# A change to a kernel

A Trainium2 kernel in raw Bass. Each change is traced through the code before it is run; then its result is given, and at the end why.

## The reference

~~~python
import numpy as np
import jax
import jax.numpy as jnp
def _softmax(x, axis=-1):
    return jax.nn.softmax(x, axis=axis)
def _gelu(x):
    return jax.nn.gelu(x, approximate=True)
def _silu(x):
    return jax.nn.silu(x)
def _sigmoid(x):
    return jax.nn.sigmoid(x)
def _layernorm(x, axis=-1, eps=1e-05):
    m = jnp.mean(x, axis=axis, keepdims=True)
    v = jnp.var(x, axis=axis, keepdims=True)
    return (x - m) / jnp.sqrt(v + eps)
def _scatter_add(tgt, idx, src, axis=0):
    return tgt.at[idx].add(src)
def _segment_sum(src, seg, n):
    return jax.ops.segment_sum(src, seg, n)
kernel_name = 'mk_adaln_d1_jaxref_r8_694864'
def setup_inputs(seed: int=0):
    np.random.seed(seed)
    _w = jnp.asarray
    def _L0_attn_setup():
        import jax, jax.numpy as jnp
        import numpy as np
        HIDDEN = 256
        NUM_HEADS = 16
        HEAD_DIM = HIDDEN // NUM_HEADS
        key = jax.random.key(seed)
        ks = jax.random.split(key, 5)
        B, S, H = (2, 256, HIDDEN)
        qkv_bound = float(np.sqrt(6.0 / (H + 3 * H)))
        out_bound = float(np.sqrt(6.0 / (H + H)))
        return {'x': jax.random.normal(ks[0], (B, S, H), dtype=jnp.float32), 'W_qkv': jax.random.uniform(ks[1], (3 * H, H), minval=-qkv_bound, maxval=qkv_bound, dtype=jnp.float32), 'b_qkv': jnp.zeros((3 * H,), dtype=jnp.float32), 'W_out': jax.random.uniform(ks[2], (H, H), minval=-out_bound, maxval=out_bound, dtype=jnp.float32), 'b_out': jnp.zeros((H,), dtype=jnp.float32)}
    _L0_attn_in = _L0_attn_setup()
    def _L0_ffn_setup():
        import jax, jax.numpy as jnp
        import numpy as np
        H = 256
        I = 176
        E = 16
        G = 4
        TOPK_GROUP = 2
        K = 4
        SI = 2 * I
        SCALE = 1.0
        NORM = True
        B, S = (4, 64)
        def _swiglu(h):
            g, u = jnp.split(h, 2, axis=-1)
            return jax.nn.silu(g) * u
        def _combine_weights(xt, gate_w):
            T = xt.shape[0]
            scores = jax.nn.softmax(xt @ gate_w.T, axis=-1)
            group_scores = scores.reshape(T, G, E // G).max(axis=-1)
            _, gidx = jax.lax.top_k(group_scores, TOPK_GROUP)
            gmask = jnp.zeros((T, G), bool).at[jnp.arange(T)[:, None], gidx].set(True)
            emask = jnp.repeat(gmask, E // G, axis=1)
            masked = jnp.where(emask, scores, 0.0)
            w, eidx = jax.lax.top_k(masked, K)
            if NORM:
                w = w / (w.sum(-1, keepdims=True) + 1e-20)
            w = w * SCALE
            return jnp.zeros((T, E), xt.dtype).at[jnp.arange(T)[:, None], eidx].add(w)
        key = jax.random.key(seed)
        ks = jax.random.split(key, 6)
        sc = lambda fan_in: 1.0 / np.sqrt(fan_in)
        return {'x': jax.random.normal(ks[0], (B, S, H), jnp.float32), 'gate_w': jax.random.normal(ks[1], (E, H), jnp.float32) * sc(H), 'expert_up_w': jax.random.normal(ks[2], (E, 2 * I, H), jnp.float32) * sc(H), 'expert_down_w': jax.random.normal(ks[3], (E, H, I), jnp.float32) * sc(I), 'shared_up_w': jax.random.normal(ks[4], (2 * SI, H), jnp.float32) * sc(H), 'shared_down_w': jax.random.normal(ks[5], (H, SI), jnp.float32) * sc(SI)}
    _L0_ffn_in = _L0_ffn_setup()
    _L0_c = _w((lambda *s: np.random.randn(*s).astype(np.float32) * 0.05)(2, 256))
    _L0_wmod = _w((lambda *s: np.random.randn(*s).astype(np.float32) * 0.05)(256, 6 * 256) * 256 ** (-0.5))
    _d = {'L0_attn_x': _L0_attn_in['x'], 'L0_attn_W_qkv': _L0_attn_in['W_qkv'], 'L0_attn_b_qkv': _L0_attn_in['b_qkv'], 'L0_attn_W_out': _L0_attn_in['W_out'], 'L0_attn_b_out': _L0_attn_in['b_out'], 'L0_ffn_gate_w': _L0_ffn_in['gate_w'], 'L0_ffn_expert_up_w': _L0_ffn_in['expert_up_w'], 'L0_ffn_expert_down_w': _L0_ffn_in['expert_down_w'], 'L0_ffn_shared_up_w': _L0_ffn_in['shared_up_w'], 'L0_ffn_shared_down_w': _L0_ffn_in['shared_down_w'], 'L0_c': _L0_c, 'L0_wmod': _L0_wmod}
    _x0 = _d['L0_attn_x']
    _d['L0_attn_x'] = jax.random.normal(jax.random.fold_in(jax.random.key(seed), 1), (2, 1024, 256), dtype=_x0.dtype)
    del _x0
    return _d
def reference(L0_attn_x, L0_attn_W_qkv, L0_attn_b_qkv, L0_attn_W_out, L0_attn_b_out, L0_ffn_gate_w, L0_ffn_expert_up_w, L0_ffn_expert_down_w, L0_ffn_shared_up_w, L0_ffn_shared_down_w, L0_c, L0_wmod):
    def _L0_attn_ref(x, W_qkv, b_qkv, W_out, b_out):
        import jax, jax.numpy as jnp
        import numpy as np
        HIDDEN = 256
        NUM_HEADS = 16
        HEAD_DIM = HIDDEN // NUM_HEADS
        B, S, H = x.shape
        qkv = x @ W_qkv.T + b_qkv
        q, k, v = jnp.split(qkv, 3, axis=-1)
        def to_heads(t):
            return t.reshape(B, S, NUM_HEADS, HEAD_DIM).transpose(0, 2, 1, 3)
        q, k, v = (to_heads(q), to_heads(k), to_heads(v))
        scale = HEAD_DIM ** (-0.5)
        scores = jnp.einsum('bnqd,bnkd->bnqk', q, k) * scale
        causal = jnp.triu(jnp.ones((S, S), dtype=bool), k=1)
        scores = jnp.where(causal, -jnp.inf, scores)
        attn = jax.nn.softmax(scores, axis=-1)
        out = jnp.einsum('bnqk,bnkd->bnqd', attn, v)
        out = out.transpose(0, 2, 1, 3).reshape(B, S, H)
        return out @ W_out.T + b_out
    def _L0_ffn_ref(x, gate_w, expert_up_w, expert_down_w, shared_up_w, shared_down_w):
        import jax, jax.numpy as jnp
        import numpy as np
        H = 256
        I = 176
        E = 16
        G = 4
        TOPK_GROUP = 2
        K = 4
        SI = 2 * I
        SCALE = 1.0
        NORM = True
        B, S = (4, 64)
        def _swiglu(h):
            g, u = jnp.split(h, 2, axis=-1)
            return jax.nn.silu(g) * u
        def _combine_weights(xt, gate_w):
            T = xt.shape[0]
            scores = jax.nn.softmax(xt @ gate_w.T, axis=-1)
            group_scores = scores.reshape(T, G, E // G).max(axis=-1)
            _, gidx = jax.lax.top_k(group_scores, TOPK_GROUP)
            gmask = jnp.zeros((T, G), bool).at[jnp.arange(T)[:, None], gidx].set(True)
            emask = jnp.repeat(gmask, E // G, axis=1)
            masked = jnp.where(emask, scores, 0.0)
            w, eidx = jax.lax.top_k(masked, K)
            if NORM:
                w = w / (w.sum(-1, keepdims=True) + 1e-20)
            w = w * SCALE
            return jnp.zeros((T, E), xt.dtype).at[jnp.arange(T)[:, None], eidx].add(w)
        Bq, Sq, _ = x.shape
        xt = x.reshape(-1, H)
        cw = _combine_weights(xt, gate_w)
        out = jnp.zeros_like(xt)
        for e in range(E):
            a = _swiglu(xt @ expert_up_w[e].T)
            out = out + cw[:, e:e + 1] * (a @ expert_down_w[e].T)
        out = out + _swiglu(xt @ shared_up_w.T) @ shared_down_w.T
        return out.reshape(Bq, Sq, H)
    x = L0_attn_x
    mod = (_silu(L0_c) @ L0_wmod).reshape(L0_c.shape[0], 6, 1, -1)
    sa, ca, ga, sb, cb, gb = (mod[:, 0], mod[:, 1], mod[:, 2], mod[:, 3], mod[:, 4], mod[:, 5])
    ga = (2 * (ga >= 0) - 1) * jnp.maximum(jnp.abs(ga), 0.25)
    gb = (2 * (gb >= 0) - 1) * jnp.maximum(jnp.abs(gb), 0.25)
    h = _layernorm(x, axis=-1) * (1 + ca) + sa
    x = x + ga * _L0_attn_ref(h, L0_attn_W_qkv, L0_attn_b_qkv, L0_attn_W_out, L0_attn_b_out)
    h = _layernorm(x, axis=-1) * (1 + cb) + sb
    x = x + gb * _L0_ffn_ref(h, L0_ffn_gate_w, L0_ffn_expert_up_w, L0_ffn_expert_down_w, L0_ffn_shared_up_w, L0_ffn_shared_down_w)
    return x
_drawn_inputs = setup_inputs
def setup_inputs(seed=0):
    import zlib
    import numpy as np
    out = dict(_drawn_inputs(seed))
    spreads = {'L0_attn_b_qkv': (0.0, 0.309), 'L0_attn_b_out': (0.0, 0.303)}
    factors = {'L0_attn_W_qkv': 2.676}
    for name, (base, spread) in spreads.items():
        noise = np.random.default_rng([zlib.crc32(name.encode()), seed]).standard_normal(out[name].shape)
        drawn = base * np.exp(spread * noise) if base else spread * noise
        out[name] = jnp.asarray(drawn.astype(out[name].dtype))
    for name, factor in factors.items():
        out[name] = (out[name] * factor).astype(out[name].dtype)
    return out
~~~

## The kernel

This version passes the check below. Parts that the changes do not touch are left out, as marked.

~~~python
from contextlib import ExitStack
import concourse.bass as bass
from concourse import mybir
F32 = mybir.dt.float32
F32R = mybir.dt.float32r
BF16 = mybir.dt.bfloat16
F16 = mybir.dt.float16
I32 = mybir.dt.int32
U32 = mybir.dt.uint32
ALU = mybir.AluOpType
ACT = mybir.ActivationFunctionType
AX = mybir.AxisListType
# ... lines 13 to 29 left out
NE, EI = 16, 176
# ... lines 31 to 36 left out
EW = 2 * HIW + H
RAW = HIW + H
NSH = 2
FEATS = [min(P, SI - f * P) for f in range(-(-SI // P))]
FC = len(FEATS)
SUP = 2 * SI
# ... lines 43 to 45 left out
NW = NSH + NE
# ... lines 47 to 49 left out
ROWW = H + META
STR = T + P
SPARE = NB - T * TOPK // P
XROWS = NE * STR + SPARE * P
# ... lines 54 to 89 left out
def interleave():
# ... lines 91 to 93 left out
    for p in range(HEADS):
# ... lines 95 to 103 left out
        if p % HG == PRODUCTS_AFTER:
# ... lines 105 to 113 left out
            order.append(("late", s))
# ... lines 115 to 158 left out
LATE_POOL = {
# ... lines 160 to 162 left out
    (5, 4): [("rows", 0, 0)], (5, 5): [("rows", 0, 1)], (5, 6): [("rows", 0, 2)], (5, 7): [("rows", 0, 3)],
    (6, 4): [("rows", 1, 0)], (6, 5): [("rows", 1, 1)], (6, 6): [("rows", 1, 2)], (6, 7): [("rows", 1, 3)],
# ... lines 165 to 180 left out
LATE_DVE = {
# ... lines 182 to 184 left out
    (7, 9): [("xl", 0), ("lo", 3)], (7, 10): [("rows", 2, t) for t in range(TPC)], (7, 11): [("lo", 4)],
}
POST_DVE = {
# ... lines 188 to 190 left out
    2.5: [("rows", 3, t) for t in range(TPC)] + [("route", 2, 26, 30)], 5: [("soft", 3), ("route", 3, 1, 24)], 5.5: [("xl", 2)],
# ... lines 192 to 202 left out
def bank_uses():
# ... lines 204 to 207 left out
    def work(piece, early):
# ... lines 209 to 211 left out
        book(piece, "t" if early else piece[2] if fixed is None else fixed)
    book(("max", 0, 0), "t")
    for n in range(NIT):
        for what, i in ORDER:
# ... lines 216 to 219 left out
            if what == "late":
# ... lines 221 to 236 left out
AHR = 5
GRING, YRING = 4, 4
# ... lines 239 to 247 left out
assert MIN_NEEDED % YRING == 0
# ... lines 249 to 257 left out
def program(nc, x, wqk, bqk, wv, bv, wout, bout, cT, wmod, wgate, wsh, wexp, qkd, modrows, hTd, xd, padd, zd, wd, out):
    with ExitStack() as ctx:
        def sem(name):
            return ctx.enter_context(nc.semaphore(name))
        class Area:
            def __init__(self, start, size):
                self.at, self.end = start, start + size
            def put(self, name, shape, dt):
                t = nc.alloc_sbuf_tensor_at(name, shape, dt, offset=self.at)
# ... lines 267 to 269 left out
                self.at += -(-size // 32) * 32
                assert self.at <= self.end, (name, self.at - self.end)
                return t
        KEEP, ROWSZ, ATT, OUTSZ, EARLY = 18560, 7168, 110592, 28672, 47872
        BASE = 16512
        keep = Area(BASE, KEEP)
        X = keep.put("X", [P, NT, H], F32)
        cS = keep.put("cS", [P, KH, B], F32)
        cE = keep.put("cE", [P, 3, KH, B], F32)
        modT = keep.put("modT", [P, 4, B], F32)
        ident = keep.put("ident", [P, P], F32)
        identb = keep.put("identb", [P, P], BF16)
        mask = keep.put("mask", [P, P], BF16)
        mxA = keep.put("mxA", [P, KT, HG], F32)
        mxB = keep.put("mxB", [P, TPC, HG], F32)
        mr = keep.put("mr", [P, HG, TPC], F32)
        MP = keep.put("MP", [P, 3, HG, TPC], BF16)
        MT = [keep.put(f"MT{i}", [3 * HG * TPC, P], BF16) for i in range(2)]
        R = keep.put("R", [P, TPC, HG], F32)
        tick = keep.put("tick", [P, NMASK], F32)
        rows = Area(BASE + KEEP, ROWSZ)
        Wo = rows.put("Wo", [P, KH, H], F32)
        Bo = rows.put("Bo", [P, H], F32)
        gate = rows.put("gate", [P, B, H], F32)
        gbias = rows.put("gbias", [P, B, H], F32)
        rows = Area(BASE + KEEP, ROWSZ)
        Hx0 = rows.put("Hx0", [P, TPC, ROWW], F32)
        TQ = rows.put("TQ", [P, NT, TOPK], F32)
        EBR = rows.put("EBR", [P, NB], F32)
        dg = rows.put("dg", [P, 2, NB + 1], F16)
        YIX = rows.put("YIX", [P, NB], U32)
        W4 = rows.put("W4", [P, NT, TOPK], F32)
        RK = rows.put("RK", [P, TPC, TOPK], F32)
        pos = rows.put("pos", [P, NT, TOPK], U32)
        prow = rows.put("prow", [P, NE], I32)
        ebt = rows.put("ebt", [1, NB + 1], I32)
        rbt = rows.put("rbt", [1, NB + 1], I32)
        ytmp = [rows.put(f"ytmp{i}", [P, TOPK], F32) for i in range(2)]
        att0 = BASE + KEEP + ROWSZ
        att = Area(att0, ATT)
        Vall = att.put("Vall", [P, NIT, KT, HG, 32], F32)
        Qs, Ks, Vst = {}, {}, {}
        for i in (2, 0, 1):
            Qs[i] = att.put(f"Qs{i}", [P, S // CH, HG, CH], BF16)
            Ks[i] = att.put(f"Ks{i}", [P, HG, S], BF16)
            Vst[i] = att.put(f"Vst{i}", [P, KT, HG * 32], F32)
        Pr = [att.put(f"Pr{i}", [P, 2, CH], F32) for i in range(4)]
        outs = Area(att0 + ATT, OUTSZ)
        AP = outs.put("AP", [P, 2, 3, 4, CH], BF16)
# ... lines 319 to 323 left out
        OT = [outs.put(f"OT{i}", [P, CH], F32) for i in range(2)]
        early0 = att0 + ATT + OUTSZ
        early = Area(early0, EARLY)
        hh = [early.put(f"hh{i}", [P, KH, CH], F32R) for i in range(2)]
        hl = [early.put(f"hl{i}", [P, KH, CH], F32R) for i in range(2)]
        Rq = [early.put(f"Rq{i}", [P, CH], F32) for i in range(2)]
        Wqkh, Wqkl = (early.put(n, [P, KH, 2 * H], F32R) for n in ("Wqkh", "Wqkl"))
        Wvh, Wvl = (early.put(n, [P, KH, H], F32R) for n in ("Wvh", "Wvl"))
        Wm = early.put("Wm", [P, KH, 6 * H], F32)
        Bqk = early.put("Bqk", [P, 4], F32)
        Bvb = early.put("Bvb", [P, KH, P], F32)
        Bvc = early.put("Bvc", [P, KH], F32)
        stats = early.put("stats", [P, NT, 6], F32)
        mv = early.put("mv", [P, NT, 2], F32)
        vare, rvar, rstd = (early.put(n, [P, NT], F32) for n in ("vare", "rvar", "rstd"))
# ... lines 339 to 344 left out
            "p (m b) -> p m b", b=B) for i in range(3)]
        MCT = raw[0:MCOL, KH * 3 * H + 4 * MCOL:KH * 3 * H + 4 * MCOL + P]
        xn = [Pr[i][:, :, :].rearrange("p a (t h) -> p (a t) h", h=H) for i in range(2)]
        Fq = [Pr[2 + m // 2][:, m % 2, :] for m in range(4)]
        W = nc.alloc_sbuf_tensor_at("W", [P, NW, EW], F32R, offset=att0)
        Wraw = [nc.alloc_sbuf_tensor_at(f"Wraw{k}", [P, RAW], F32, offset=att0 + (k * EW + HIW) * 4) for k in range(NW)]
        Wsh = W[:, 0:NSH, :].rearrange("p a n -> p (a n)")
        Wshraw = [nc.alloc_sbuf_tensor_at(f"Wshraw{i}", [P, SHALF], F32, offset=att0 + (SHW + i * SHALF) * 4) for i in range(NSH)]
        spare = Area(att0 + 61440, 45056)
        SX, XH = [None, None], [None, None]
        for i in range(2):
            SX[i] = spare.put(f"SX{i}", [P, KH, CH], F32)
            XH[i] = spare.put(f"XH{i}", [P, KH, CH], F32R)
        s_gate = [spare.put(f"s_gate{i}", [P, CH], F32) for i in range(2)]
        s_act = [spare.put(f"s_act{i}", [P, CH], F32) for i in range(2)]
        s_ah, s_al = [], []
        for i in range(AHR):
            s_ah.append(spare.put(f"s_ah{i}", [P, CH], F32R))
            s_al.append(spare.put(f"s_al{i}", [P, CH], F32R))
        under = Area(early0, att0 + NW * EW * 4 - early0)
        AT = under.put("AT", [P, KH, CH], F32)
        Wog = under.put("Wog", [P, B, KH, H], F32)
        hv = under.put("hv", [P, KH, CH], F32)
        SBr = under.put("SBr", [P, B, H], F32)
        CBr = under.put("CBr", [P, B, H], F32)
        Z = nc.alloc_sbuf_tensor_at("Z", [P, NT, TOPK, H], F32, offset=att0 + (NSH + 1) * EW * 4)
        assert (NSH + 1) * EW + NT * TOPK * H <= PLACE[NW - 1] * EW
        DG = nc.alloc_sbuf_tensor_at("DG", [P, 2 * len(PE_PAIRS), TOPK, P], F32, offset=att0)
        assert 2 * len(PE_PAIRS) * TOPK * P <= (NSH + 1) * EW and PLACE[NSH] == NSH
        late = Area(att0 + NW * EW * 4, early0 + EARLY - att0 - NW * EW * 4)
        PRE_AT = late.at
        SA, SH = [], []
        for i in range(2):
            SA.append(nc.alloc_sbuf_tensor_at(f"SA{i}", [P, RAW], F32, offset=PRE_AT + 2 * i * RAW * 4))
            SH.append(nc.alloc_sbuf_tensor_at(f"SH{i}", [P, RAW], F32R, offset=PRE_AT + (2 * i + 1) * RAW * 4))
        G = [late.put(f"G{i}", [P, ROWW], F32) for i in range(GRING)]
        xh = [late.put(f"xh{i}", [P, H], F32R) for i in range(2)]
        xl = [late.put(f"xl{i}", [P, H], F32R) for i in range(2)]
        sg = [late.put(f"sg{i}", [P, EI], F32) for i in range(2)]
        assert late.at <= PRE_AT + 2 * RAW * 4
        late.at = PRE_AT + 2 * RAW * 4
        ah = [late.put(f"ah{i}", [P, 2 * P], F32R) for i in range(2)]
        al = [late.put(f"al{i}", [P, 2 * P], F32R) for i in range(2)]
        Y0_AT = late.at
        Yall = late.put("Y", [P, YRING, H], F32)
        Y = [Yall[:, i, :] for i in range(YRING)]
        hot = late.put("hot", [P, TPC, TOPK, NE], F16)
        PROD = late.put("PROD", [P, NE * NE], F32)
        assert late.at <= PRE_AT + 4 * RAW * 4
        late.at = PRE_AT + 4 * RAW * 4
        lowincl = late.put("lowincl", [P, NE, NE], F32)
        estr = late.put("estr", [P, NE], F32)
        act_a = [late.put(f"act_a{i}", [P, 2 * P], F32) for i in range(2)]
        Dr = [late.put(f"Dr{i}", [P, H], F32R) for i in range(2)]
        GBr = late.put("GBr", [P, B, H], F32)
        Wg = late.put("Wg", [P, KH, NE], F32)
        iota16 = late.put("iota16", [P, NE], F32)
        part = late.put("part", [P, 1], F32)
        lowg = late.put("lowg", [P, NGR, NGR], F32)
        tri = rows.put("tri", [P, P], F16)
        ones = late.put("ones", [P, P], F16)
        stats2 = late.put("stats2", [P, TPC, 6], F32)
        mv2 = late.put("mv2", [P, TPC, 2], F32)
        rstd2 = late.put("rstd2", [P, TPC], F32)
        rvar2 = late.put("rvar2", [P, 2 * TPC], F32)
        rt = {name: late.put("rt_" + name, [P, TPC] + shape, F32) for name, shape in (
            ("max", []), ("sum", []), ("rec", []), ("logit", [NE]), ("exp", [NE]), ("kept", [NE]), ("group", [NGR]),
            ("ggt", [NGR, NGR]), ("geq", [NGR, NGR]), ("grank", [NGR]), ("gsel", [NGR]), ("val", [8]),
            ("wsum", []), ("weps", []), ("wrec", []))}
        top = late.put("top", [P, TPC, 8], U32)
        SEL = late.put("SEL", [P, NT, NE], F16)
        late1, late2 = (PROD[0:1, i * (NB + 1):(i + 1) * (NB + 1)] for i in range(2))
        nb1, nb2, nblk, ends, gap, cmp, cgap = (late.put(n, [P, NE], F32) for n in (
            "nb1", "nb2", "nblk", "ends", "gap", "cmp", "cgap"))
        zcount, zwait = nb1[0:1, 0:YRING], nb2[0:1, 0:YRING].bitcast(I32)
        ecol, eclip, rsum, rcol = (late.put(n, [P, 1], F32) for n in ("ecol", "eclip", "rsum", "rcol"))
        PADM = nc.alloc_sbuf_tensor_at("PADM", [P, NE + SPARE, META], F32, offset=Y0_AT)
        PADZ = nc.alloc_sbuf_tensor_at("PADZ", [P, H], F32, offset=Y0_AT + 1024)
        allb = [ctx.enter_context(nc.psum_tensor(f"bank{i}", [P, CH], F32))[:, :] for i in range(8)]
        mbank, ebank, pvb, tb = allb[0:RING], allb[RING:2 * RING], allb[6], allb[7]
        wbank = {"t": tb, 0: allb[0], 1: allb[1], 2: allb[6]}
        xbank, ubank, abank, ybank = allb[3], allb[4:6], allb[6], allb[7]
        s_up, s_out = (allb[4:6], allb[2:4]), allb[6:8]
        x_in = [sem(f"x_in{c}") for c in range(NC)]
        c_in = sem("c_in")
        mod_in = sem("mod_in")
        qk_in = sem("qk_in")
        v_in = sem("v_in")
        w_in = sem("w_in")
        ident_done = sem("ident_done")
        const_done = sem("const_done")
        negc_exp = sem("negc_exp")
        silu_c = sem("silu_c")
        mod_ps = sem("mod_ps")
        mod_read = sem("mod_read")
        modrow_step = sem("modrow_step")
        modrow_out = sem("modrow_out")
        modrow_in = sem("modrow_in")
        ln_step = sem("ln_step")
        rstd_done = sem("rstd_done")
        xn_ready = sem("xn_ready")
        xnT_ps = sem("xnT_ps")
        hT_ready = sem("hT_ready")
        hT_low = sem("hT_low")
        wsplit_hi = sem("wsplit_hi")
        wsplit_lo = sem("wsplit_lo")
        qk_ps = sem("qk_ps")
        qk_high = sem("qk_high")
        qk_read = sem("qk_read")
        parts_done = [sem(f"parts_done{i}") for i in range(B)]
        split_step = sem("split_step")
        rest_done = sem("rest_done")
        round_done = sem("round_done")
        parts_out = [sem(f"parts_out{i}") for i in range(2)]
        v_ps = sem("v_ps")
        v_read = sem("v_read")
        staged_v = [sem(f"staged_v{i}") for i in range(SLOTS)]
        staged = [sem(f"staged{i}") for i in range(SLOTS)]
        m_ps = sem("m_ps")
        m_red = sem("m_red")
        mp_step = sem("mp_step")
        mpT_ps = sem("mpT_ps")
        aug_in = [[sem(f"aug_in{i}_{h}") for h in range(2)] for i in range(SLOTS)]
        e_ps = sem("e_ps")
        exp_done = sem("exp_done")
        masked = sem("masked")
        pv_done = sem("pv_done")
        ot_ready = sem("ot_ready")
        oT_ps = sem("oT_ps")
        rec_done = sem("rec_done")
        bank_read = {"t": sem("t_read"), 0: sem("w0_read"), 1: sem("w1_read"), 2: sem("w2_read")}
        xb_ready = sem("xb_ready")
        xg_ready = sem("xg_ready")
        wog_done = sem("wog_done")
        fconst = sem("fconst")
        wg_in = sem("wg_in")
        aT_ps = sem("aT_ps")
        y1_ps = sem("y1_ps")
        ln2_step = sem("ln2_step")
        rstd2_done = sem("rstd2_done")
        h_step = sem("h_step")
        h_rows = sem("h_rows")
        hT_out = x_in
        x2T_ps = sem("x2T_ps")
        logit_ps = sem("logit_ps")
        rexp_done = sem("rexp_done")
        route_step = sem("route_step")
        px_ps = sem("px_ps")
        cnt_ps = sem("cnt_ps")
        tot_step = sem("tot_step")
        tab_ps = sem("tab_ps")
        tab_ready = sem("tab_ready")
        prow_ready = sem("prow_ready")
        pad_made = sem("pad_made")
        pad_kept = sem("pad_kept")
        pad_out = sem("pad_out")
        meta = sem("meta")
        xs_out = [sem(f"xs_out{c}") for c in range(NC)]
        yix_step = sem("yix_step")
        w_raw = [sem(f"landed{i}") for i in range(NW)]
        z_in = w_raw[0:NT]
        w_hi = sem("w_hi")
        w_tail = sem("w_tail")
        w_dt = sem("w_dt")
        w_lo = sem("w_lo")
        pads = sem("pads")
# ... lines 511 to 532 left out
        y_sc = [sem(f"y_sc{i}") for i in range(YRING)]
# ... lines 534 to 576 left out
        def pad_experts(queue, which, lo, hi):
            queue.wait_ge(prow_ready, 1)
            queue.wait_ge(pad_kept, 16 * 4)
            _, first = nc.values_load_multi_w_load_instructions(
                prow[0:1, lo:hi], engines=(which,), min_val=0, max_val=NE * STR - P,
                skip_runtime_bounds_check_because="an expert's stretch has room for every token and the rows behind")
# ... lines 583 to 621 left out
        def _(sp):
# ... lines 623 to 673 left out
            def keep_pads():
# ... lines 675 to 679 left out
                spare = xd[NE * STR:XROWS, :].rearrange("(e p) w -> p e w", p=P)
                sp.dma_start(spare[:, :, 0:H], zeros.broadcast_to([P, SPARE, H])).then_inc(pad_kept, 16)
                sp.dma_start(spare[:, :, H:ROWW], PADM[:, NE:NE + SPARE, :]).then_inc(pad_kept, 16)
# ... lines 683 to 724 left out
            def body(n, at, first, last):
# ... lines 726 to 766 left out
                slot = at(0)[0]
# ... lines 768 to 795 left out
            def load_block(b):
# ... lines 797 to 816 left out
                sp.dma_start(G[b % GRING][:, :], xd.rearrange("(n p) w -> n p w", p=P)[bass.ds(where[b], 1)].rearrange(
# ... lines 818 to 837 left out
            sends = [sp.value_load(zwait[:, i:i + 1], min_val=16 * (MIN_NEEDED // YRING), max_val=16 * -(-NB // YRING))
                     for i in range(YRING)]
            for i in range(YRING):
                sp.wait_ge(y_sc[i], sends[i])
# ... lines 842 to 852 left out
            for i in range(YRING):
                sp.wait_ge(y_sc[i], 16 * len(range(i, NB, YRING)))
            sp.wait_ge(out_done, 16 * (NT // 2 + 1))
        @block.gpsimd
        def _(pool):
# ... lines 858 to 946 left out
            def root(c):
                pool.wait_ge(ln2_step, LN2_STEPS * (c + 1))
                if c == 0:
                    nc.gpsimd.memset(rvar2[:, TPC:2 * TPC], -0.5)
                nc.gpsimd.tensor_scalar(rvar2[:, 0:TPC], mv2[:, :, 1], EPS, None, ALU.add).then_inc(rstd2_done, 1)
                pool.wait_ge(rstd2_done, 2 * c + 1)
                nc.gpsimd.tensor_tensor(rstd2[:, :], rvar2[:, 0:TPC], rvar2[:, TPC:2 * TPC], ALU.pow).then_inc(rstd2_done, 1)
            def make_rows(c, t):
                n, b = c * TPC + t, c // (S // CH)
                rows_waits(pool, c, t)
                nc.gpsimd.tensor_scalar(chosen(c)[:, t, 0:H], X[:, n, :], mv2[:, t, 0:1], rstd2[:, t:t + 1],
                                        ALU.subtract, ALU.mult).then_inc(h_step, 1)
                pool.wait_ge(h_step, 2 * n + 1)
                nc.gpsimd.tensor_tensor(chosen(c)[:, t, 0:H], chosen(c)[:, t, 0:H], CBr[:, b, :], ALU.mult).then_inc(h_step, 1)
                pool.wait_ge(h_step, 2 * n + 2)
                nc.gpsimd.tensor_tensor(chosen(c)[:, t, 0:H], chosen(c)[:, t, 0:H], SBr[:, b, :], ALU.add).then_inc(h_rows, 1)
            def send_rows(c, lo, hi):
                if lo == 0:
                    pool.wait_ge(h_rows, TPC * (c + 1))
                    nc.gpsimd.tensor_copy(chosen(c)[:, :, H + TOPK:ROWW], TQ[:, c * TPC:(c + 1) * TPC, :]).then_inc(meta, 1)
                    pool.wait_ge(route_step, c * ROUTE_STEPS + POS_DONE)
                    pool.wait_ge(meta, c + 1)
                for i in range(lo, hi):
                    t, j = i // TOPK, i % TOPK
                    nc.gpsimd.indirect_dma_start(
                        out=xd, out_offset=bass.IndirectOffsetOnAxis(ap=pos[:, c * TPC + t, j:j + 1], axis=0),
                        in_=chosen(c)[:, t, :], in_offset=None).then_inc(xs_out[c], 16)
            def split_item(k):
                a, h = SA[(k - PRE) % 2], SH[(k - PRE) % 2]
                n = HIW // 4
                pool.wait_ge(w_raw[k], RAW_IN)
                for i in range(4):
                    nc.gpsimd.tensor_copy(h[:, i * n:(i + 1) * n], a[:, i * n:(i + 1) * n])
                nc.gpsimd.tensor_copy(h[:, HIW:RAW], a[:, HIW:RAW]).then_inc(w_raw[k], 1)
                pool.wait_ge(w_raw[k], HIGH_MADE)
                nc.gpsimd.tensor_tensor(h[P // 2:P, HIW:RAW], a[P // 2:P, HIW:RAW], h[P // 2:P, HIW:RAW].bitcast(F32),
                                        ALU.subtract).then_inc(w_raw[k], 1)
                pool.wait_ge(w_raw[k], TAIL_MADE)
                for i in range(4):
                    cols = slice(i * n, (i + 1) * n)
                    ins = nc.gpsimd.tensor_tensor(a[:, cols].bitcast(F32R), a[:, cols], h[:, cols].bitcast(F32), ALU.subtract)
                ins.then_inc(w_raw[k], 1)
            def work(piece):
                what = piece[0]
                if what == "setup":
                    setup()
                if what == "bias":
                    add_bias(piece[1])
                if what == "const":
                    constants()
                if what == "root":
                    root(piece[1])
                if what == "rows":
                    make_rows(piece[1], piece[2])
                if what == "send":
                    send_rows(piece[1], piece[2], piece[3])
                if what == "pads":
                    make_pads()
            def body(n, at, first, last):
                if n == -1:
                    return
                for s in range(NS):
                    if on_diagonal(s):
                        for pair in range(HG // 2):
                            k = masked_before(s) + pair
                            pool.wait_ge(exp_done, n * (EXP * HEADS) + EXP * (HG * s + 2 * pair + 2))
                            nc.gpsimd.tensor_tensor(tick[:, k:k + 1], ident[:, 0:1], ident[:, 0:1], ALU.mult)
                            v = Pr[(2 * s + pair) % 4][:, :, 0:P]
                            nc.gpsimd.affine_select(out=v, in_=v, compare_op=ALU.is_ge, fill=0.0, base=0,
                                                    pattern=[[0, 2], [1, P]], channel_multiplier=-1).then_inc(masked, 1)
                    for piece in LATE_POOL.get((n, s), ()):
                        work(piece)
                    for k in PRE_POOL.get((n, s), ()):
                        split_item(k)
            attention(body)
            for s in range(-1, SN):
                for piece in POST_POOL.get(s, ()):
                    work(piece)
            def scatter_block(b):
                pool.wait_ge(y_read, b + 1)
                pool.wait_ge(yix_step, 2 * b + 2)
                nc.gpsimd.indirect_dma_start(
                    out=zd, out_offset=bass.IndirectOffsetOnAxis(ap=YIX[:, b:b + 1], axis=0),
                    in_=Y[b % YRING], in_offset=None).then_inc(y_sc[b % YRING], 16)
            for s in range(NB + 2):
                if s >= 2:
                    scatter_block(s - 2)
        @block.scalar
        def _(act):
            act.wait_ge(c_in, 16)
            nc.scalar.activation(cE[:, 0], cS[:, :, :], ACT.Exp, scale=-1.0).then_inc(negc_exp, 1)
            def root_first(c):
                act.wait_ge(ln_step, LN_STEPS * (c + 1))
                cols = slice(c * TPC, (c + 1) * TPC)
                nc.scalar.activation(rstd[:, cols], rvar[:, cols], ACT.Sqrt).then_inc(rstd_done, 1)
            root_first(0)
            act.wait_ge(qk_in, 32)
            nc.scalar.activation(Wqkh[:, :, :], Wqk, ACT.Copy).then_inc(wsplit_hi, 1)
            def hT_evict(c, k):
                b = c // (S // CH)
                n = KH * c + k
                act.wait_ge(xnT_ps, n + 1)
                if n == 0:
                    act.wait_ge(mod_read, 2)
                if c:
                    act.wait_ge(hT_low, n - KH + 1)
                if c == NC - 1 and k == 0:
                    act.wait_ge(hT_ready, 2 * KH * c + 2)
                if c < NC - 1:
                    nc.scalar.activation(OT[k][:, :], allb[k], ACT.Identity,
                                         scale=modT[:, 2 + k, b:b + 1], bias=modT[:, k, b:b + 1]).then_inc(hT_ready, 1)
                if c >= 2:
                    act.wait_ge(v_ps, 2 * (c - 1))
                nc.scalar.activation(hh[c % 2][:, k, :], allb[k], ACT.Identity,
                                     scale=modT[:, 2 + k, b:b + 1], bias=modT[:, k, b:b + 1]).then_inc(hT_ready, 1)
            def round_tile(c, i):
                dst, src = PT[c % 2][:, part_at(M_ORDER[i], 1), M_ORDER[i], :], Rq[i % 2][:, :]
                if c < S // CH:
                    act.wait_ge(split_step, 4 * c + i + 1)
                    nc.scalar.activation(dst, src, ACT.Copy).then_inc(qk_high, 1)
                else:
                    act.wait_ge(rest_done, 4 * (c - S // CH) + i + 1)
                    nc.scalar.activation(dst, src, ACT.Copy).then_inc(round_done, 1)
            def copy_values(c, v):
                act.wait_ge(v_ps, 2 * c + v + 1)
                if c == 0 and v == 0:
                    act.wait_ge(const_done, ONES_MADE)
                b, kt = c // (S // CH), (c % (S // CH)) * TPC + 2 * v
                for u in range(2):
                    ins = nc.scalar.activation(
                        Vall[:, b * NG:(b + 1) * NG, kt + u, :, 0:HD],
                        allb[6 + v][:, u * H:(u + 1) * H].rearrange("p (g j d) -> p g j d", g=NG, j=HG), ACT.Copy)
                ins.then_inc(v_read, 1)
            hT_evict(0, 0)
            hT_evict(0, 1)
            root_first(1)
            act.wait_ge(v_in, 32)
            nc.scalar.activation(Wvh[:, :, :], Wv, ACT.Copy).then_inc(wsplit_hi, 1)
            for c in range(NC):
                for i, m in enumerate(M_ORDER):
                    n = 4 * c + i
                    bank = allb[QK_RING + n % QK_RING]
                    act.wait_ge(qk_ps, n + 1)
                    if c >= 2:
                        if c > 2:
                            act.wait_ge(parts_done[1], 4 * (c - 3) + i + 1)
                        nc.scalar.activation(Fq[m], bank, ACT.Identity, bias=Bqk[:, m:m + 1]).then_inc(qk_read, 1)
                        act.wait_ge(parts_out[c % 2], 16 * 4 * PART_DMAS)
                        nc.scalar.activation(PT[c % 2][:, part_at(m, 0), m, :], bank, ACT.Identity,
                                             bias=Bqk[:, m:m + 1]).then_inc(qk_read, 1)
                    else:
                        nc.scalar.activation(PT[c % 2][:, part_at(m, 0), m, :], bank, ACT.Identity,
                                             bias=Bqk[:, m:m + 1]).then_inc(qk_high, 1)
                    if i == 1 and c == NC - 2:
                        hT_evict(c + 1, 1)
                        hT_evict(c + 1, 0)
                    if i:
                        round_tile(c, i - 1)
                    elif c > 2:
                        round_tile(c - 1, 3)
                    if i == 3 and c < S // CH:
                        round_tile(c, i)
                    if i == c + 2 and c + 2 < NC:
                        root_first(c + 2)
                        if c + 2 == NC - 1:
                            act.wait_ge(silu_c, 3)
                            nc.scalar.activation(cE[:, 0], cE[:, 2], ACT.Exp, scale=-1.0)
# ... lines 1114 to 1169 left out
            def body(n, at, first, last):
# ... lines 1171 to 1231 left out
            def copy_block(u):
                act.wait_ge(y_ps, u + 1)
                if u >= YRING:
                    act.wait_ge(y_sc[u % YRING], 16 * (u // YRING))
                elif u % 2 == 0:
                    act.wait_ge(x_add, 2 * NC - 1 + u // 2)
                nc.scalar.activation(Y[u % YRING], ybank[:, 0:H], ACT.Copy).then_inc(y_read, 1)
# ... lines 1239 to 1266 left out
        def _(dve):
# ... lines 1268 to 1454 left out
            def route(c, lo, hi):
# ... lines 1456 to 1493 left out
                with nc.allow_low_precision(reason="ones and zeros, at most one of them a one"):
# ... lines 1495 to 1543 left out
            def count_sends():
                ts = nc.vector.tensor_scalar
                ts(zcount, iota16[0:1, 0:YRING], ends[0:1, NE - 1:NE], None, ALU.subtract).then_inc(tot_step, 1)
                dve.wait_ge(tot_step, TOT_STEPS + 1)
                ts(zcount, zcount, -1.0 / YRING, (YRING - 1.0) / (2 * YRING), ALU.mult, ALU.add).then_inc(tot_step, 1)
# ... lines 1549 to 1574 left out
            def work(piece):
# ... lines 1576 to 1582 left out
                if what == "rows":
# ... lines 1584 to 1600 left out
            def body(n, at, first, last):
# ... lines 1602 to 1622 left out
                if last:
                    max_copy(n, 1, at(-1))
# ... lines 1625 to 1632 left out
                for what, i in ORDER:
# ... lines 1634 to 1639 left out
                    if what == "max" and i == 1:
                        max_copy(n, 1, None if n == 0 else at(-1))
                    if what == "max" and i == 0:
                        max_copy(n + 1, 0, at(0))
# ... lines 1644 to 1677 left out
            def find_outputs(b):
                g, tmp = G[b % GRING], ytmp[b % 2]
# ... lines 1680 to 1684 left out
            for s in range(-1, SN):
# ... lines 1686 to 1691 left out
                if s >= 0 and S_ORDER[s][0] == "d" and not any(s in late for late in LATE_SUMS.values()):
# ... lines 1693 to 1751 left out
        def _(pe):
# ... lines 1753 to 1980 left out
            def body(n, at, first, last):
# ... lines 1982 to 1984 left out
                (slot, turn), (nxt, nxt_turn) = at(0), at(1)
# ... lines 1986 to 1990 left out
                for what, i in ORDER:
# ... lines 1992 to 1995 left out
                    if what == "products":
# ... lines 1997 to 2004 left out
                        elif n:
                            products(n - 1, at(-1)[0], NS - 1)
# ... lines 2007 to 2010 left out
                    if what == "late":
# ... lines 2012 to 2034 left out
            def down_parts(c, i, u, features):
                one = c == NC - 1
                tokens = slice((2 * i + u) * P, (2 * i + u + 1) * P)
                for f in features:
                    n, at, w = FEATS[f], (FC * c + f) % AHR, KH * SUP + f * H
                    for m, (a, first) in enumerate(((s_ah, w), (s_ah, SHW + w), (s_al, w))):
                        ins = nc.tensor.matmul(s_out[i][:, u * H:(u + 1) * H], a[at][0:n, tokens], Wsh[0:n, first:first + H],
# ... lines 2042 to 2064 left out
            def turn_unit(u):
# ... lines 2066 to 2070 left out
                for k in range(KH):
                    ins = nc.tensor.transpose(xbank[:, k * P:(k + 1) * P], G[u % GRING][:, k * P:(k + 1) * P], ident[:, :])
# ... lines 2073 to 2203 left out
    args.append(nc.dram_tensor("expert_rows", (ZROWS, H), F32, kind="Internal").ap())
# ... lines 2205 to 2209 left out
~~~

## The check

Each version is built for the chip and then run in the instruction-level simulator with its race detector on. The run must end, and the outputs must be finite and agree with the reference within bounds. A version can fail by a data race, a semaphore race, a deadlock, NaN or inf, wrong values, a read of memory that it has not written, or a refusal by the build. The simulator fills memory that was never written with NaN and refuses most reads of bytes that still belong to an earlier tile.

## Change 1, to the kernel above

~~~diff
--- before.py
+++ after.py
@@ -1027,7 +1027,7 @@
                 pool.wait_ge(yix_step, 2 * b + 2)
                 nc.gpsimd.indirect_dma_start(
                     out=zd, out_offset=bass.IndirectOffsetOnAxis(ap=YIX[:, b:b + 1], axis=0),
-                    in_=Y[b % YRING], in_offset=None).then_inc(y_sc[b % YRING], 16)
+                    in_=Y[b % YRING], in_offset=None, compute_op=ALU.add).then_inc(y_sc[b % YRING], 16)
             for s in range(NB + 2):
                 if s >= 2:
                     scatter_block(s - 2)
~~~

### Trace

1. The diff is one hunk. In `scatter_block(b)`, the GpSimd indirect DMA from `Y[b % YRING]` to `zd`, indexed by `YIX[:, b:b + 1]`, gains `compute_op=ALU.add`. It touches DRAM tensor `zd`, SBUF ring `Y` (4 slots) and semaphores `y_sc[0..3]`. The index, shape and increment stay as they were; no PSUM bank is touched.

2. Is the instruction legal on its queue? `nc.gpsimd.indirect_dma_start` is issued from GpSimd, so it is software descriptor generation. The Trainium skill's DMA page ties per-element accumulate during a DMA to exactly that path. `Yall` is `[P, YRING, H]` in F32, and the only `Internal` tensor printed with a row-of-H shape is `nc.dram_tensor("expert_rows", (ZROWS, H), F32, kind="Internal")`, so no cast arises. Neither the engine nor the dtype gives the build a reason to refuse.

3. Do the semaphores still count? For b = 0 the queue waits `y_read >= 1` and `yix_step >= 2`, reads slot 0 and adds 16 to `y_sc[0]`. For b = 4 it waits `y_read >= 5` and `yix_step >= 10`. Before that, `copy_block(4)` waits `y_sc[4 % 4] >= 16 * 1`, so slot 0 is refilled only after scatter 0 has landed. A middle trip, b = 33, uses slot 1, and `copy_block(33)` waits `y_sc[1] >= 128`, the eight scatters b = 1, 5, ..., 29. At the end, `sp.wait_ge(y_sc[i], 16 * len(range(i, NB, YRING)))` counts every send once. Increments are 16 as before, so neither a hang nor a semaphore race follows.

4. Is the source side changed? `Y` was read by the DMA before and still is. `y_read` is attached to the ScalarE copy into `Y[u % YRING]`, and `scatter_block` waits for it. The ordering on Y closes with `pool.wait_ge(y_read, b + 1)`.

5. What does the destination side now read? A plain scatter only writes rows of `zd`; an accumulating one reads its destination and writes the sum. The DMA page states this read-then-write behaviour for accumulating DMAs, direct or indirect. So the question is who wrote the addressed `zd` row before b = 0.

6. Search for an earlier writer of `zd`. In the printed lines `zd` is a parameter of `program` and the `out=` of `scatter_block`. `expert_rows` is created as `Internal`, so no input data fills it. The zero writes that are printed go elsewhere: `spare = xd[NE * STR:XROWS, :]` receives `zeros.broadcast_to(...)`, and `PADM` goes to the same `xd` rows. `PADZ` is an SBUF tile. No printed line clears `zd`. Lines 623 to 673 and others are left out; they cannot be inspected. The plain scatter needed no clear, because it overwrites each row it addresses.

7. Run the values. For b = 0, partition p has row r = `YIX[p, 0]`. `zd[r, 0:256]` was never written and holds the NaN fill. NaN plus `Y[0][p, :]` is NaN, and that sum lands at `zd[r]`. A middle block, b = 32, addresses other rows, equally unwritten; the last, b = NB - 1, does the same.

8. Does the NaN reach a result? `Z` is `[P, NT, TOPK, H]`, with `z_in = w_raw[0:NT]` naming its loads after the `sends` waits. Its size matches one row per token and choice, and `W4` and `DG` serve the weighted sum; the load lines themselves are left out. A weight times NaN is NaN, so `out` would be non-finite in essentially every row.

9. Is there also a fault among concurrent scatters? Blocks b and b + 1 use different `y_sc` semaphores and nothing orders their DMAs. If both named one row, such as a row for padding, an addition could be lost, as the DMA page warns for accumulates beside other accesses. The real token rows should be distinct, one per token and choice. The rows that padding uses reach `YIX` through `find_outputs`, lines 1680 to 1684, left out. This stays possible; step 7 occurs on every schedule.

10. Weighing: legality, Y reuse and semaphore counts close. The certain fault is the add onto never-written `zd`, met at the first scatter. With the NaN fill it should surface as NaN; a refusal of the unwritten read is the close alternative, and a race on shared padding rows is less likely. The forecast is a failure by NaN.

Verdict before the run: it produces NaN or inf (chance of passing: 4 in 100).

### Result

The version produced NaN or inf.

~~~text
NonfiniteError: expert_rows has 131072 nan elements, 100%
~~~

## Trying a fix

Steps 5 to 7 found this fault. The message's `expert_rows` is `zd`; 131072 equals 128 * 4 * 256, likely one token tile's `Z` load, and 100% means every value there carries the fill that the added `compute_op=ALU.add` kept. A zero fill ordered before the first scatter is missing.

~~~diff
--- before.py
+++ after.py
@@ -508,4 +508,8 @@
         w_dt = sem("w_dt")
         w_lo = sem("w_lo")
+        z_clear = sem("z_clear")
+        zfull = zd.shape[0] // P * P
+        zleft = zd.shape[0] - zfull
+        z_cleared = 32 if zleft else 16
         pads = sem("pads")
         sx_in = [sem(f"sx_in{i}") for i in range(2)]
@@ -678,4 +682,9 @@
                              zeros.broadcast_to([P, NE, H])).then_inc(pad_kept, 16)
                 sp.dma_start(padd.rearrange("e p w -> p e w")[:, :, H:ROWW], PADM[:, 0:NE, :]).then_inc(pad_kept, 16)
+                sp.dma_start(zd[0:zfull, :].rearrange("(e p) w -> p e w", p=P),
+                             zeros.broadcast_to([P, zfull // P, H])).then_inc(z_clear, 16)
+                if zleft:
+                    sp.dma_start(zd[zfull:zfull + zleft, :], PADZ[0:zleft, :]).then_inc(z_clear, 16)
+                sp.wait_ge(z_clear, z_cleared)
                 spare = xd[NE * STR:XROWS, :].rearrange("(e p) w -> p e w", p=P)
                 sp.dma_start(spare[:, :, 0:H], zeros.broadcast_to([P, SPARE, H])).then_inc(pad_kept, 16)
@@ -1023,4 +1032,5 @@
                 for piece in POST_POOL.get(s, ()):
                     work(piece)
+            pool.wait_ge(z_clear, z_cleared)
             def scatter_block(b):
                 pool.wait_ge(y_read, b + 1)
~~~

All rows of `zd` become zero before GpSimd's first add, so a row addressed once receives 0 + Y. SP waits for the clear before it sends the spare pads, so `pad_kept` at 64 also covers the extra reads of the zero tile. The risks are unseen: how `zeros` is shaped, whether one more semaphore fits, and whether padding blocks share a row, where concurrent adds would race. The same sharing was already a write conflict before, which favours a pass. Chance of passing: 77 in 100.

The patched version passed the check.

The run confirms that a zeroed `zd` is enough for the accumulating scatter to pass this check; the patched version was not run on a chip. The patch cures the fault and keeps `compute_op=ALU.add`. The spare-row writes now queue behind `sp.wait_ge(z_clear, z_cleared)`. The tail branch and each wait were not tested alone. That `pad_kept` at 64 guards the reuse of the zero tile rests on left-out lines.

## Why change 1 failed

An accumulating DMA reads its destination before it writes the sum, by the Trainium skill's DMA page, so every addressed row needs a defined value first, here zero; the NaN fill is the check's. The plain scatter overwrote its rows and never read them, which protected these lines before the change. A chip would be harmed too (not run): each sum would include whatever bytes HBM held, possibly an earlier run's rows.

The trace in hindsight. The forecast was right, by the right cause. Steps 5 to 7 decided it and hold.

The result settles step 10's doubt between NaN and a refused read. Steps 6 and 8 rested on left-out lines for an earlier clear and for the `Z` loads; the 100% agrees with both, and the patched version, which adds a clear and keeps the add, bears out step 6. The message names `expert_rows`, not `out`, so step 8's NaN in `out` was not shown.

Step 9's shared padding rows were a guess. The patched version still accumulates, and the race detector found no conflict there; which rows the padding uses is not shown.

To carry over. When a scatter gains an accumulate operand, look for the write that initialises every destination row before the first add; a buffer that was only ever overwritten may have none.
